# A change to a kernel

A Trainium2 kernel in raw Bass. Each change is traced through the code before it is run; then its result is given, and at the end why.

## The inputs

From the reference program:

~~~python
kernel_name = 'mk_dlrm_tower_d1_rec_r8_524a89'
~~~

The reference program's inputs, by name, type and shape:

~~~text
dense_ctx: float32 [512, 16]
ids: int32 [512, 39]
tbl_0: float32 [1250, 16]
tbl_1: float32 [1250, 16]
tbl_2: float32 [125000, 16]
tbl_3: float32 [1250, 16]
tbl_4: float32 [1250, 16]
tbl_5: float32 [125000, 16]
tbl_6: float32 [125000, 16]
tbl_7: float32 [12500, 16]
tbl_8: float32 [125000, 16]
tbl_9: float32 [1000, 16]
tbl_10: float32 [1000, 16]
tbl_11: float32 [125000, 16]
tbl_12: float32 [1000, 16]
tbl_13: float32 [1250, 16]
tbl_14: float32 [1000, 16]
tbl_15: float32 [12500, 16]
tbl_16: float32 [1250, 16]
tbl_17: float32 [125000, 16]
tbl_18: float32 [1000, 16]
tbl_19: float32 [12500, 16]
tbl_20: float32 [12500, 16]
tbl_21: float32 [12500, 16]
tbl_22: float32 [1000, 16]
tbl_23: float32 [12500, 16]
tbl_24: float32 [12500, 16]
tbl_25: float32 [1000, 16]
tbl_26: float32 [12500, 16]
tbl_27: float32 [1000, 16]
tbl_28: float32 [125000, 16]
tbl_29: float32 [1000, 16]
tbl_30: float32 [1000, 16]
tbl_31: float32 [1250, 16]
tbl_32: float32 [1000, 16]
tbl_33: float32 [1250, 16]
tbl_34: float32 [12500, 16]
tbl_35: float32 [1250, 16]
tbl_36: float32 [1250, 16]
tbl_37: float32 [1000, 16]
tbl_38: float32 [12500, 16]
W_top1: float32 [400, 512]
b_top1: float32 [512]
W_top2: float32 [512, 256]
b_top2: float32 [256]
W_top3: float32 [256, 1]
L0_rec_w0: float32 [1521, 128]
L0_rec_w1: float32 [4992, 128]
L0_rec_w2: float32 [4992, 128]
L0_rec_b0: float32 [128]
L0_rec_b1: float32 [128]
L0_rec_b2: float32 [128]
~~~

## The kernel

This version passes the check below. Parts that the changes do not touch are left out, as marked.

~~~python
import concourse.bass as bass
import numpy as np
from concourse import mybir
from contextlib import ExitStack
FIELDS = 39
EMB = 16
BATCH = 512
UNITS = 128
TOP1, TOP2 = 512, 256
CB = 32
CHUNKS = BATCH // CB
ROWS = CB * EMB
COLS = 128
TILES = ROWS // COLS
GATHERS = 10
SLOT_FIELDS = 128 // CB
LAST_SLOTS = FIELDS * CB - (GATHERS - 1) * 128
OFFSETS = (FIELDS + 1) // 2
PER_TILE = 128 // FIELDS
PAIR_OFFSETS = list(range(2, OFFSETS))
PAIR_TILES = len(PAIR_OFFSETS) // PER_TILE
PAIR_ROWS = PER_TILE * FIELDS
EXTRA = 128 - PAIR_ROWS
EXTRA_PAIRS = [(0, 0, 1, FIELDS - 1), (2, 2 * EXTRA, 2 * EXTRA + 1, 2 * EXTRA - 1)]
SQUARES = PAIR_TILES
PAIR_GROUPS = [[0, 1], [2, 3], [4, 5], [6]]
NP = len(PAIR_GROUPS)
PICKED = 3
SCRATCH_FIELDS = FIELDS + 5 * SLOT_FIELDS
DMA_SCRATCH = 4096
PER_BANK = 4
A_BANKS = 5
BANKS = -(-FIELDS // PER_BANK)
D_BANKS = BANKS - A_BANKS
A_FIELDS = A_BANKS * PER_BANK - 1
D_FIELDS = FIELDS - A_FIELDS
ADDS = A_BANKS - 1
LEFT = (D_FIELDS - 3, D_FIELDS - 2)
TOTAL = (D_FIELDS - 4) % PER_BANK
MERGES = 3
A_RING, D_RING = 2, 3
SUMS = 5
LEAD = 7
PATTERN = ["D", "A"] * 5
JOBS = []
for _it in range(CHUNKS + 1):
    JOBS += [(1, _it, _q) for _q in range(TILES)] if _it < CHUNKS else []
    JOBS += [(2, _it - 1, _q) for _q in range(TILES)] if _it else []
NJ = len(JOBS)
JOB_AT = {j: n for n, j in enumerate(JOBS)}
def step_at(it, q):
    return JOB_AT[(1, it, q) if q < TILES else (2, it - 1, q - TILES)]
FINISHES = [(0, 0, None, None), (0, 1, (0, 3), (0, 16)), (1, 0, (step_at(1, 0), 3), (step_at(1, 1), 0))]
for _it in range(1, CHUNKS + 1):
    if _it >= 2:
        _q = 0 if _it < CHUNKS else TILES
        FINISHES.append((2, _it - 2, (step_at(_it, _q), 3), (step_at(_it, _q + 1), 3)))
    if _it < CHUNKS - 1:
        FINISHES.append((0, _it + 1, (step_at(_it, 3), 0), (step_at(_it, 3), 14)))
    if _it < CHUNKS:
        FINISHES.append((1, _it, (step_at(_it, 4), 3), (step_at(_it, 5), 3 if _it < CHUNKS - 1 else 1)))
FINISHES.append((2, CHUNKS - 1, None, None))
FINISH_NO = {(k, c): f for f, (k, c, _, _) in enumerate(FINISHES)}
NORMS = [([(0, 0)], None, None, None), ([(0, 1)], (1, 1), (1, 0), (1, 4)),
         ([(1, 0)], (step_at(1, 1), 3), (step_at(1, 1), 1), (step_at(1, 1), 9))]
for _it in range(1, CHUNKS + 1):
    if _it < CHUNKS - 1:
        NORMS.append(([(0, _it + 1)], (step_at(_it, 4), 1), (step_at(_it, 4), 0), (step_at(_it, 4), 6)))
    _items = [(1, _it)] if _it < CHUNKS else []
    _items += [(2, _it - 2)] if _it >= 2 else []
    if _it == CHUNKS - 1:
        NORMS.append((_items, (step_at(_it, 5), 4), (step_at(_it, 5), 1), (step_at(_it, 5), 9)))
    else:
        NORMS.append((_items, (step_at(_it, 5), 7), (step_at(_it, 5), 3), (step_at(_it, 6), 2)))
NORMS.append(([(2, CHUNKS - 1)], None, None, None))
HALVES_AT = {}
for _b, (_items, _, _, _at) in enumerate(NORMS):
    for _k, _c in _items:
        if _at and _k < 2:
            if _c == (1 if _k == 0 else 0):
                HALVES_AT[_k + 1, _c] = (1, 3) if _k == 0 else (step_at(1, 1), 4)
            else:
                HALVES_AT[_k + 1, _c] = (step_at(_c - 1, 5), 0) if _k == 0 else \
                    (step_at(_c, 6), 1) if _c < CHUNKS - 1 else (step_at(_c, 5), 3)
NORM_NO = {item: b for b, (items, _, _, _) in enumerate(NORMS) for item in items}
PAIRS_AT, SQUARES_AT, PAIR_MATMULS_AT = {}, {}, {}
for _c in range(1, CHUNKS):
    _it = _c - 1
    if _it == 0:
        _made = []
        _summed = {(0, 0): [0, 1], (0, 2): [2, 3], (0, 4): [4, 5], (0, 6): [6]}
    else:
        _first = (step_at(_it, 0), 2) if _it == 1 else (step_at(_it - 1, 7), 12)
        _made = [_first, (step_at(_it, 0), 12), (step_at(_it, 1), 12 if _it > 1 else 17), (step_at(_it, 2), 5)]
        _summed = {(step_at(_it, 0), 5): [0], (step_at(_it, 0), 8): [1], (step_at(_it, 1), 1): [2],
                   (step_at(_it, 1), 4): [3], (step_at(_it, 2), 1): [4], (step_at(_it, 2), 4): [5],
                   (step_at(_it, 2), 8): [6]}
    if _it:
        SQUARES_AT[step_at(_it, 1), 3] = _c
    PAIRS_AT.update({at: (_c, p) for p, at in enumerate(_made)})
    PAIR_MATMULS_AT.update({at: (_c, tiles) for at, tiles in _summed.items()})
TURNS_AT = {((0, 4) if _c == 1 else (step_at(_c - 1, 3), 2)): _c for _c in range(1, CHUNKS)}
TURN_COPIES_AT = {((0, 2) if _c == 1 else (step_at(_c - 1, 3), 1)): _c for _c in range(1, CHUNKS)}
W_LOADS = {1: [(0, 16), (16, 28), (28, 39)], 2: [(0, 14), (14, 27), (27, 39)]}
W_PIECES = {1: [(0, 16), (16, 28), (28, 39)], 2: [(0, 7), (7, 14), (14, 21), (21, 27), (27, 33), (33, 39)]}
GATHERS_BEFORE = 7
# ... lines 107 to 109 left out
CTX_ROWS = 2 * 32 + EMB
CTX_STEP = step_at(5, 0)
TOP_AT = {(NJ - 1, 2): 0, (NJ - 1, 4): 1, (NJ - 1, 6): 2}
FEATURE_AT = [0, BATCH, 2 * BATCH + CB]
def cin_kernel(nc, idx_in, base_in, table, ctx_t, w0a, w0b, w1, w2, b0, b1, b2,
               w_top1, b_top1, w_top2, b_top2, w_top3, out):
    f32, f32r, i32 = mybir.dt.float32, mybir.dt.float32r, mybir.dt.int32
    ALU, ACT, AX = mybir.AluOpType, mybir.ActivationFunctionType, mybir.AxisListType
    F32_MAX = float(np.finfo(np.float32).max)
    scratch = nc.dram_tensor("x_scratch", [CHUNKS, SCRATCH_FIELDS * CB, EMB], f32, kind="Internal").ap()
    with ExitStack() as ctx:
        def sb(name, shape, dt=f32):
            return ctx.enter_context(nc.sbuf_tensor(name, shape, dt))
        def pb(name):
            return ctx.enter_context(nc.psum_tensor(name, [128, 512], f32))
        def sem(name):
            return ctx.enter_context(nc.semaphore(name))
        ids_sb = sb("ids_sb", [128, CHUNKS * GATHERS], i32)
        base_sb = sb("base_sb", [128, GATHERS], i32)
        idx = sb("idx", [128, 2, GATHERS], i32)
        gathered = sb("gathered", [128, 2, GATHERS, EMB])
        x_pairs = sb("x_pairs", [128, PAIR_TILES + 2, ROWS])
        x_rot = x_pairs[:, 0:PAIR_TILES, :]
        x_reps = [x_pairs[:, PAIR_TILES + i, :] for i in range(2)]
        x_rep = x_reps[0]
        z0 = sb("z0", [128, PAIR_TILES + 1, ROWS])
        w0_sb = sb("w0_sb", [128, PAIR_TILES + 1, UNITS])
        z0s = sb("z0s", [PAIR_ROWS, ROWS], f32r)
        w0s = sb("w0s", [PAIR_ROWS, UNITS], f32r)
        low_rows = sb("low_rows", [128, 2])
        ones = sb("ones", [128, 128])
        identity = sb("identity", [128, 128])
        w_raw = {k: sb(f"w{k}_raw", [128, FIELDS, UNITS]) for k in (1, 2)}
        w_hi = {k: sb(f"w{k}_hi", [128, FIELDS, UNITS], f32r) for k in (1, 2)}
        w_lo = {k: sb(f"w{k}_lo", [128, FIELDS, UNITS], f32r) for k in (1, 2)}
        t = sb("t", [128, 3, ROWS])
        squares = sb("squares", [128, ROWS])
        dsum = sb("dsum", [128, 3, CB])
        ssq = sb("ssq", [128, 3, CB])
        root = sb("root", [128, 3, CB])
        r_first = sb("r_first", [128, 3, CB])
        h = sb("h", [128, FEATURE_AT[2] + BATCH])
        prev = sb("prev", [128, 2, ROWS])
        prev_hi = {k: sb(f"prev{k}_hi", [128, 2, ROWS], f32r) for k in (1, 2)}
        prev_lo = {k: sb(f"prev{k}_lo", [128, 2, ROWS], f32r) for k in (1, 2)}
        x_col = sb("x_col", [128, 3, TILES, FIELDS + 1])
        sums = sb("sums", [128, SUMS, PER_BANK, UNITS])
        scaled = sb("scaled", [128, A_BANKS - 1, PER_BANK, UNITS])
        twice = scaled[0:FIELDS, 0, 0, 0:2 * FIELDS]
        turns = scaled[0:FIELDS, 1, 0:PICKED, :]
        w0b_sb = scaled[:, 2:4, :, :].rearrange("p a i u -> p (a i) u")[:, 0:PAIR_TILES, :]
        bias = sb("bias", [128, 3])
        top1c_sb = sb("top1c_sb", [CTX_ROWS, TOP1], f32r)
# ... lines 163 to 191 left out
        w_hi_made = {k: sem(f"w{k}_hi_made") for k in (1, 2)}
        w_lo_made = {k: sem(f"w{k}_lo_made") for k in (1, 2)}
        ones_made = sem("ones_made")
        identity_made = sem("identity_made")
# ... lines 196 to 198 left out
        x_squared = sem("x_squared")
        squares_hi_made = sem("squares_hi_made")
        twice_made = sem("twice_made")
        turns_made = sem("turns_made")
        picked = sem("picked")
        pairs_made = sem("pairs_made")
        pairs_summed = sem("pairs_summed")
        x_turn_done = sem("x_turn_done")
        x_col_made = sem("x_col_made")
        a_ready = sem("a_ready")
        a_scaled = sem("a_scaled")
        a_added = sem("a_added")
        d_ready = sem("d_ready")
        d_added = sem("d_added")
        merged = sem("merged")
        turn_done = sem("turn_done")
        biased = sem("biased")
        squared = sem("squared")
        values_summed = sem("values_summed")
        squares_summed = sem("squares_summed")
        norm_done = sem("norm_done")
        root_done = sem("root_done")
        root_tried = sem("root_tried")
        prev_first_made = sem("prev_first_made")
        prev_first_hi_made = sem("prev_first_hi_made")
# ... lines 224 to 234 left out
        top_bias_loaded = sem("top_bias_loaded")
        h1_ps = sem("h1_ps")
        h1_done = sem("h1_done")
        h2_ps = sem("h2_ps")
        h2_done = sem("h2_done")
        y_ps = sem("y_ps")
        y_done = sem("y_done")
        y_stored = sem("y_stored")
        PAIR_LOADS = [2 * PER_TILE + 3, 2 * PER_TILE + 3, PER_TILE, 0]
        NOT_LOADED = [PER_TILE + 2, 1, 0, 0]
        R_STEPS = 4
        TOP_LOADS = 2 * 3 + 2
        def a_fields_of(a):
            return min(PER_BANK, A_FIELDS - a * PER_BANK)
        def d_fields_of(d):
            return min(PER_BANK, D_FIELDS - d * PER_BANK)
        def d_count(n, d):
            return n * D_FIELDS + min(PER_BANK * (d + 1), D_FIELDS)
        def gathered_by(c):
            return 16 * GATHERS * (c // 2 + 1)
        def x_of(c, q, m):
            return x_col[:, c % 3, q, m:m + 1]
        def load_rows(queue, c, p, to, first, dims):
            rows = scratch[c, :, :].rearrange("(m b) e -> m (b e)", b=CB)
            at = rows[first:first + 1, :]
            queue.dma_start(to, bass.AP(at.tensor, at.offset, dims + [[1, ROWS]])).then_inc(pairs_loaded[p], 16)
        def load_reps(queue, c, p):
            for kk in range(PER_TILE):
                load_rows(queue, c, p, x_reps[p][kk * FIELDS:(kk + 1) * FIELDS, :], 0, [[ROWS, FIELDS]])
            load_rows(queue, c, p, x_reps[p][PAIR_ROWS:128, :], EXTRA_PAIRS[p][1], [[2 * ROWS, EXTRA]])
        def load_partners(queue, c, p):
            tiles = [i for i in PAIR_GROUPS[p] if c or i >= PICKED]
            if tiles:
                for kk in range(PER_TILE):
                    load_rows(queue, c, p, x_rot[kk * FIELDS:(kk + 1) * FIELDS, tiles[0]:tiles[0] + len(tiles), :],
                              PAIR_OFFSETS[PER_TILE * tiles[0] + kk], [[ROWS, FIELDS], [PER_TILE * ROWS, len(tiles)]])
            if p < 2:
                tile, _, *partners = EXTRA_PAIRS[p]
                for i, partner in enumerate(partners):
                    if tile + i in tiles:
                        load_rows(queue, c, p, x_rot[PAIR_ROWS:128, tile + i, :], partner, [[2 * ROWS, EXTRA]])
        def pairs_landed(c, p):
            return 16 * ((c + 1) * PAIR_LOADS[p] - NOT_LOADED[p])
        raws = {1: w1, 2: w2}
        def load_raw(queue, k, part):
            lo, hi = W_LOADS[k][part]
            queue.dma_start(w_raw[k][:, lo:hi, :], raws[k][:, lo:hi, :]).then_inc(w_loaded[k][part], 16)
        def bdim(ap):
            return ap.rearrange("p (b e) -> p b e", e=EMB)
        def feature_columns(items):
            k, c = items[0]
            first = h[:, FEATURE_AT[k] + c * CB:FEATURE_AT[k] + (c + 1) * CB]
            ats = [FEATURE_AT[k] + c * CB for k, c in items]
            steps = {b - a for a, b in zip(ats, ats[1:])} or {CB}
            assert len(steps) == 1
            return bass.AP(first.tensor, first.offset, [first.ap[0], [steps.pop(), len(items)], [1, CB]])
        block = ctx.enter_context(nc.Block())
        @block.gpsimd
        def _(pool):
            def make_rows(c):
                nc.gpsimd.tensor_tensor(out=idx[:, c % 2, :], in0=ids_sb[:, c * GATHERS:(c + 1) * GATHERS],
                                        in1=base_sb[:, :], op=ALU.add).then_inc(idx_made, 1)
            def start_chunk(c):
                if c >= 2:
                    pool.wait_ge(scratch_stored, (c - 1) * 48)
                pool.wait_ge(idx_made, c + 1)
            def gather(c, j):
                n = 128 if j < GATHERS - 1 else LAST_SLOTS
                nc.gpsimd.indirect_dma_start(
                    out=gathered[0:n, c % 2, j, :], out_offset=None, in_=table[:, :],
                    in_offset=bass.IndirectOffsetOnAxis(ap=idx[0:n, c % 2, j:j + 1], axis=0)
                ).then_inc(gather_done[c % 2], 16)
                if j == GATHERS // 2 and 1 <= c < CHUNKS - 1:
                    pool.wait_ge(gather_done[(c - 1) % 2], gathered_by(c - 1))
                    make_rows(c + 1)
            def add_bank(at):
                n, a = divmod(at, A_BANKS)
                if n >= NJ or a == 0:
                    return
                pool.wait_ge(a_scaled, at + 1)
                if a > 1:
                    pool.wait_ge(a_added, ADDS * n + a - 1)
                w = a_fields_of(a)
                nc.gpsimd.tensor_tensor(out=sums[:, n % SUMS, 0:w, :], in0=sums[:, n % SUMS, 0:w, :],
                                        in1=scaled[:, a - 1, 0:w, :], op=ALU.add).then_inc(a_added, 1)
            def low(k, c):
                pool.wait_ge(prev_hi_made[k], c + 1)
                nc.gpsimd.tensor_tensor(out=prev_lo[k][:, c % 2, :], in0=prev[:, k - 1, :],
                                        in1=prev_hi[k][:, c % 2, :].bitcast(f32),
                                        op=ALU.subtract).then_inc(prev_lo_made[k], 1)
            nc.gpsimd.memset(ones[:, :], 1.0).then_inc(ones_made, 1)
            pool.wait_ge(ones_made, 1)
            nc.gpsimd.affine_select(out=identity[:, :], in_=ones[:, :], pattern=[[-1, 128]], base=0,
                                    channel_multiplier=1, compare_op=ALU.is_equal,
                                    fill=0.0).then_inc(identity_made, 1)
            nc.gpsimd.memset(low_rows[:, :], -1.0).then_inc(low_rows_set, 1)
            for step, (col, base, sign) in enumerate(((0, -2 * FIELDS, 1), (1, -FIELDS, 1), (1, 2 * FIELDS - 1, -1))):
                pool.wait_ge(low_rows_set, step + 1)
                nc.gpsimd.affine_select(out=low_rows[:, col:col + 1], in_=low_rows[:, col:col + 1], pattern=[[0, 1]],
                                        base=base, channel_multiplier=sign, compare_op=ALU.is_ge,
                                        fill=0.0).then_inc(low_rows_set, 1)
            pool.wait_ge(ids_loaded, 32)
            make_rows(0)
            make_rows(1)
            start_chunk(0)
            for j in range(GATHERS):
                gather(0, j)
            start_chunk(1)
            for j in range(GATHERS):
                gather(1, j)
            start_chunk(2)
            for j in range(GATHERS_BEFORE):
                gather(2, j)
            for at in range(LEAD):
                add_bank(at)
            for n in range(NJ):
                k, c, q = JOBS[n]
                it, place = (c, q) if k == 1 else (c + 1, q + TILES)
                per_step = 3 if it == 0 else 2
                first = place * per_step if it + 2 < CHUNKS else GATHERS
                if it == 0:
                    first += GATHERS_BEFORE
                elif it + 2 < CHUNKS and place == 0:
                    start_chunk(it + 2)
                for a in range(A_BANKS):
                    add_bank(A_BANKS * n + LEAD + a)
                    if 1 <= a <= per_step and first + a - 1 < GATHERS:
                        gather(it + 2, first + a - 1)
                    for item, at in HALVES_AT.items():
                        if at == (n, a):
                            low(*item)
        @block.sync
        def _(sp):
            def store_chunk(c):
                g = gathered[:, c % 2, :, :]
                dst = scratch[c, :, :]
                full = (GATHERS - 1) * 128
                sp.wait_ge(gather_done[c % 2], gathered_by(c))
                sp.dma_start(dst[0:full, :].rearrange("(j p) e -> p j e", p=128),
                             g[:, 0:GATHERS - 1, :]).then_inc(scratch_stored, 16)
                sp.dma_start(dst[full:full + LAST_SLOTS, :].rearrange("(j p) e -> p j e", p=LAST_SLOTS),
                             g[0:LAST_SLOTS, GATHERS - 1:GATHERS, :]).then_inc(scratch_stored, 16)
                sp.dma_start(dst[FIELDS * CB:SCRATCH_FIELDS * CB, :].rearrange("(j p) e -> p j e", p=128),
                             g[:, 0:5, :]).then_inc(scratch_stored, 16)
# ... lines 379 to 381 left out
            for c in range(CHUNKS):
# ... lines 383 to 396 left out
                if c == 4:
                    sp.wait_ge(w_lo_made[1], len(W_PIECES[1]))
                    sp.wait_ge(w_lo_made[2], len(W_PIECES[2]))
                    sp.wait_ge(ctx_cleared, 1)
                    for row in range(0, CTX_ROWS, 32):
# ... lines 402 to 411 left out
        def _(act):
            def split_high(k, piece):
                lo, hi = W_PIECES[k][piece]
                part = [first <= lo < last for first, last in W_LOADS[k]].index(True)
                act.wait_ge(w_loaded[k][part], 16)
                nc.scalar.activation(w_hi[k][:, lo:hi, :], w_raw[k][:, lo:hi, :], ACT.Copy).then_inc(w_hi_made[k], 1)
            def scale_bank(at):
                n, a = divmod(at, A_BANKS)
                if n >= NJ:
                    return
                k, c, q = JOBS[n]
                act.wait_ge(a_ready, at + 1)
                if a == 0:
                    if n >= SUMS:
                        act.wait_ge(turn_done, n - SUMS + 1)
                    to = sums[:, n % SUMS, :, :]
                else:
                    if n >= 1:
                        act.wait_ge(a_added, ADDS * (n - 1) + a)
                    to = scaled[:, a - 1, :, :]
                for i in range(a_fields_of(a)):
                    op = nc.scalar.activation(to[:, i, :], bank_a[at % A_RING][:, i * UNITS:(i + 1) * UNITS], ACT.Copy,
                                              scale=x_of(c, q, a * PER_BANK + i))
                op.then_inc(a_scaled, 1)
            def copy_x(c):
                act.wait_ge(x_turn_done, c + 1)
                if c >= 3:
                    act.wait_ge(d_added, d_count(JOB_AT[2, c - 3, TILES - 1], D_BANKS - 1))
                nc.scalar.activation(x_col[:, c % 3, :, :], x_turned.rearrange("p (q m) -> p q m", m=FIELDS + 1),
                                     ACT.Copy).then_inc(x_col_made, 1)
            def square_x(c):
                act.wait_ge(pairs_loaded[0], pairs_landed(c, 0))
                if c:
                    act.wait_ge(pairs_made, c * NP)
                    act.wait_ge(pairs_summed, c)
                nc.scalar.activation(z0[0:PAIR_ROWS, SQUARES, :], x_rep[0:PAIR_ROWS, :],
                                     ACT.Square).then_inc(x_squared, 1)
                act.wait_ge(x_squared, c + 1)
                nc.scalar.activation(z0s[:, :], z0[0:PAIR_ROWS, SQUARES, :], ACT.Copy).then_inc(squares_hi_made, 1)
# ... lines 451 to 468 left out
            def roots(b):
                ks = [k for k, _ in NORMS[b][0]]
                act.wait_ge(norm_done, b + 1)
                act.wait_ge(root_tried, 1)
                if b:
                    act.wait_ge(r_step, b * R_STEPS)
                nc.scalar.activation(root[:, ks[0]:ks[-1] + 1, :],
                                     norm2[:, ks[0] * CB:(ks[-1] + 1) * CB].rearrange("p (k b) -> p k b", b=CB),
                                     ACT.Sqrt).then_inc(root_done, 1)
            def high(k, c):
                act.wait_ge(prev_made[k], c + 1)
                nc.scalar.activation(prev_hi[k][:, c % 2, :], prev[:, k - 1, :],
                                     ACT.Copy).then_inc(prev_hi_made[k], 1)
# ... lines 482 to 498 left out
            act.wait_ge(twice_made, 1)
            def turned_by(first, dims):
                at = twice[:, first:]
                return bass.AP(at.tensor, at.offset, [at.ap[0]] + dims)
# ... lines 503 to 520 left out
            for p in range(1, NP - 1):
                load_partners(act, 0, p)
            act.wait_ge(bias_loaded, 48)
            copy_x(0)
            square_x(0)
            finish(0, 0)
            roots(0)
            act.wait_ge(prev_first_made, 1)
            nc.scalar.activation(prev_hi[1][:, 0, 0:COLS], prev[:, 0, 0:COLS], ACT.Copy).then_inc(prev_first_hi_made, 1)
            act.wait_ge(prev_made[1], 1)
            nc.scalar.activation(prev_hi[1][:, 0, COLS:ROWS], prev[:, 0, COLS:ROWS],
                                 ACT.Copy).then_inc(prev_hi_made[1], 1)
            for at in range(LEAD):
                scale_bank(at)
                if at == LEAD - 2:
                    square_x(1)
            for n in range(NJ):
                for a in range(A_BANKS):
                    scale_bank(A_BANKS * n + LEAD + a)
                    if (n, a) in W2_HIGH_AT:
                        split_high(2, W2_HIGH_AT[n, a])
                    if (n, a) in TURN_COPIES_AT:
                        copy_x(TURN_COPIES_AT[n, a])
                    if (n, a) in SQUARES_AT:
                        square_x(SQUARES_AT[n, a])
                    if (n, a) == (CTX_STEP, 1):
                        act.wait_ge(top_loaded, TOP_LOADS * 16)
                        nc.scalar.activation(ctx_sb[:, :], ctx_raw, ACT.Copy).then_inc(ctx_hi_made, 1)
                    if (n, a) == (CTX_STEP, 2):
                        nc.scalar.activation(top1c_sb[:, :], top1c_raw, ACT.Copy).then_inc(ctx_hi_made, 1)
                    for b, (_, _, at, _) in enumerate(NORMS):
                        if at == (n, a):
                            roots(b)
                    for k, c, at, _ in FINISHES:
                        if at == (n, a):
                            finish(k, c)
# ... lines 557 to 574 left out
        def _(pe):
            def three_terms(bank, k, c, q, m, count):
                at = slice(q * COLS, (q + 1) * COLS)
                lo, hi = prev_lo[k][:, c % 2, at], prev_hi[k][:, c % 2, at]
                to = bank[:, 0:count * UNITS]
                w_h = w_hi[k][:, m:m + count, :].rearrange("p m u -> p (m u)")
                w_l = w_lo[k][:, m:m + count, :].rearrange("p m u -> p (m u)")
                nc.tensor.matmul(to, lo, w_h, start=True, stop=False)
                nc.tensor.matmul(to, hi, w_l, start=False, stop=False)
                return nc.tensor.matmul(to, hi, w_h, start=False, stop=True)
            def bank_for_act(at):
                n, a = divmod(at, A_BANKS)
                if n >= NJ:
                    return
                k, c, q = JOBS[n]
                if n == 0:
                    m = a * PER_BANK
                    pe.wait_ge(w_lo_made[1], 1 + sum(m >= lo for lo, _ in W_PIECES[1][1:]))
                if (k, c, q) == (2, 0, 0) and a == 0:
                    pe.wait_ge(w_lo_made[2], len(W_PIECES[2]))
                if n == 0 and a == 0:
                    pe.wait_ge(prev_first_lo_made, 1)
                elif a == 0 and q == (1 if (k, c) == (1, 0) else 0):
                    pe.wait_ge(prev_lo_made[k], c + 1)
                if at >= A_RING:
                    pe.wait_ge(a_scaled, at - A_RING + 1)
                three_terms(bank_a[at % A_RING], k, c, q, a * PER_BANK, a_fields_of(a)).then_inc(a_ready, 1)
            def bank_for_dve(n, d):
                k, c, q = JOBS[n]
                at = D_BANKS * n + d
                if n == 0:
                    pe.wait_ge(w_lo_made[1], len(W_PIECES[1]))
                if at >= D_RING:
                    was, bank = divmod(at - D_RING, D_BANKS)
                    if bank == D_BANKS - 1:
                        pe.wait_ge(merged, MERGES * (was + 1))
                    else:
                        pe.wait_ge(d_added, d_count(was, bank))
                three_terms(bank_d[at % D_RING], k, c, q, A_FIELDS + d * PER_BANK,
                            d_fields_of(d)).then_inc(d_ready, 1)
            def turn_sums(n):
                k, c, q = JOBS[n]
                pe.wait_ge(merged, MERGES * (n + 1))
                if q == 0 and n >= TILES:
                    k, c, _ = JOBS[n - 1]
                    pe.wait_ge(squared, FINISH_NO[k, c] + 1)
                nc.tensor.transpose(turned[:, q * COLS:(q + 1) * COLS], sums[:, n % SUMS, TOTAL, :],
                                    identity[:, :]).then_inc(turn_done, 1)
            def turn_x(c):
                pe.wait_ge(pairs_loaded[0], pairs_landed(c, 0))
                if c:
                    pe.wait_ge(x_col_made, c)
                if begun["norms"]:
                    pe.wait_ge(h_ready, begun["norms"])
                begun["turns"] += 1
                for q in range(TILES):
                    op = nc.tensor.transpose(x_turned[:, q * (FIELDS + 1):(q + 1) * (FIELDS + 1)],
                                             x_rep[0:FIELDS + 1, q * COLS:(q + 1) * COLS],
                                             identity[0:FIELDS + 1, 0:FIELDS + 1])
                op.then_inc(x_turn_done, 1)
            def pair_matmul(c, tile):
                group = [p for p in range(NP) if tile in PAIR_GROUPS[p]][0]
                if tile == 0 and c:
                    pe.wait_ge(squared, FINISH_NO[0, c - 1] + 1)
                if tile == PAIR_GROUPS[group][0]:
                    pe.wait_ge(pairs_made, c * NP + group + 1)
                rows = 128 if tile <= EXTRA_PAIRS[-1][0] + 1 else PAIR_ROWS
                if tile == SQUARES:
                    nc.tensor.matmul(acc0[:, :], w0s[:, :], z0s[:, :], start=False, stop=True).then_inc(pairs_summed, 1)
                else:
                    nc.tensor.matmul(acc0[:, :], w0_sb[0:rows, tile, :], z0[0:rows, tile, :],
                                     start=(tile == 0), stop=False)
            def norms(b):
                items = NORMS[b][0]
                ks = [k for k, _ in items]
                pe.wait_ge(squares_summed, max(FINISH_NO[item] for item in items) + 1)
                if b:
                    pe.wait_ge(h_ready, b)
                pe.wait_ge(x_col_made, begun["turns"])
                begun["norms"] += 1
                nc.tensor.matmul(norm2[:, ks[0] * CB:(ks[-1] + 1) * CB], ones[:, :],
                                 ssq[:, ks[0]:ks[-1] + 1, :].rearrange("p k b -> p (k b)"),
                                 start=True, stop=True).then_inc(norm_done, 1)
            def pick(tile):
                nc.tensor.matmul(bank_d[tile][:, :], turns[:, tile, :], x_rep[0:FIELDS, :],
                                 start=True, stop=True).then_inc(picked, 1)
            def keep_busy(count):
                for _ in range(count):
                    nc.tensor.matmul(turned[:, :], ones[:, :], w_raw[1][:, 0:4, :].rearrange("p m u -> p (m u)"),
                                     start=True, stop=True)
# ... lines 665 to 671 left out
            pe.wait_ge(turns_made, 2 * PICKED)
            pe.wait_ge(pairs_loaded[0], pairs_landed(0, 0))
            for tile in range(PICKED):
                pick(tile)
            turn_x(0)
            pe.wait_ge(w0_folded, 1)
            pe.wait_ge(w0s_made, 1)
            for tile in range(PAIR_TILES + 1):
                pair_matmul(0, tile)
            keep_busy(2)
            norms(0)
            keep_busy(2)
            for at in range(LEAD):
                bank_for_act(at)
            N1, N2 = TOP1 // 128, TOP2 // 128
            tops = [acc0, bank_a[0], bank_a[1], bank_d[0]]
            feats = [(top1c_sb, ctx_sb[:, :])] + \
                    [(top1_sb[:, k, :], h[:, FEATURE_AT[k]:FEATURE_AT[k] + BATCH]) for k in range(3)]
            def top1(n, k):
                w, x = feats[k]
                return nc.tensor.matmul(tops[n][:, :], w[:, n * 128:(n + 1) * 128], x, start=(k == 0), stop=(k == 3))
            for n in range(NJ):
                d = a = 0
                for place, whose in enumerate(PATTERN):
                    if whose == "D":
                        bank_for_dve(n, d)
                        d += 1
                    else:
                        bank_for_act(A_BANKS * n + LEAD + a)
                        a += 1
                    if place == 5 and n:
                        turn_sums(n - 1)
                    if (n, place) in TOP_AT:
                        pe.wait_ge(top_loaded, TOP_LOADS * 16)
                        pe.wait_ge(ctx_made, 2)
                        pe.wait_ge(h_ready, len(NORMS) - 2)
                        pe.wait_ge(squared, FINISH_NO[0, CHUNKS - 1] + 1)
                        top1(0, TOP_AT[n, place])
                    if (n, place) in TURNS_AT:
                        turn_x(TURNS_AT[n, place])
                    if (n, place) in PAIR_MATMULS_AT:
                        c, tiles = PAIR_MATMULS_AT[n, place]
                        for tile in tiles:
                            pair_matmul(c, tile)
                    for b, (_, at, _, _) in enumerate(NORMS):
                        if at == (n, place):
                            norms(b)
            pe.wait_ge(a_scaled, A_BANKS * NJ)
            for k in range(3):
                top1(1, k)
# ... lines 722 to 724 left out
            norms(len(NORMS) - 1)
            pe.wait_ge(d_added, NJ * D_FIELDS)
            for k in range(3):
                top1(3, k)
            pe.wait_ge(h_ready, len(NORMS))
            for n in range(N1):
                top1(n, 3).then_inc(h1_ps, 1)
# ... lines 732 to 745 left out
        def _(dve):
            def split_low(k, piece):
                lo, hi = W_PIECES[k][piece]
                dve.wait_ge(w_hi_made[k], piece + 1)
                nc.vector.tensor_tensor(out=w_lo[k][:, lo:hi, :], in0=w_raw[k][:, lo:hi, :],
                                        in1=w_hi[k][:, lo:hi, :].bitcast(f32),
                                        op=ALU.subtract).then_inc(w_lo_made[k], 1)
            def make_pairs(c, p):
                tiles = PAIR_GROUPS[p]
                count = len(tiles)
                if p == NP - 1:
                    dve.wait_ge(squares_hi_made, c + 1)
                    nc.vector.scalar_tensor_tensor(out=z0s[:, :], in0=z0s[:, :].bitcast(f32),
                                                   scalar=low_rows[0:PAIR_ROWS, 0:1], in1=z0[0:PAIR_ROWS, SQUARES, :],
                                                   op0=ALU.mult, op1=ALU.add).then_inc(pairs_made, 1)
                    return
                dve.wait_ge(pairs_loaded[p], pairs_landed(c, p))
# ... lines 763 to 765 left out
                if c == 0 and p < 2:
# ... lines 767 to 771 left out
                    mult.then_inc(pairs_made, 1)
                    return
                nc.vector.tensor_tensor(out=z0[0:rows, tiles[0]:tiles[0] + count, :],
                                        in0=x_reps[min(p, 1)][0:rows, :].unsqueeze(1).to_broadcast([rows, count, ROWS]),
                                        in1=x_rot[0:rows, tiles[0]:tiles[0] + count, :],
                                        op=ALU.mult).then_inc(pairs_made, 1)
            def taken(n, u):
                d, i = divmod(u, PER_BANK)
                return bank_d[(D_BANKS * n + d) % D_RING][:, i * UNITS:(i + 1) * UNITS]
            def add_field(n, u):
                k, c, q = JOBS[n]
                d, i = divmod(u, PER_BANK)
                if i == 0:
                    dve.wait_ge(d_ready, D_BANKS * n + d + 1)
                if u < PER_BANK:
                    dve.wait_ge(a_added, ADDS * (n + 1))
                elif u < D_FIELDS - 1:
                    dve.wait_ge(d_added, n * D_FIELDS + u + 1 - PER_BANK)
                else:
                    dve.wait_ge(merged, MERGES * n + 1)
                total = sums[:, n % SUMS, TOTAL if u == D_FIELDS - 1 else u % PER_BANK, :]
                nc.vector.scalar_tensor_tensor(
                    out=taken(n, u) if u in LEFT else total, in0=taken(n, u), scalar=x_of(c, q, A_FIELDS + u),
                    in1=total, op0=ALU.mult, op1=ALU.add).then_inc(d_added, 1)
            def merge(n, step):
                first, second = LEFT
                total = sums[:, n % SUMS, TOTAL, :]
                other = sums[:, n % SUMS, (D_FIELDS - 1) % PER_BANK, :]
                if step == 0:
                    dve.wait_ge(d_added, n * D_FIELDS + first + 1)
                    out, in0, in1 = total, taken(n, first), total
                elif step == 1:
                    dve.wait_ge(d_added, n * D_FIELDS + second + 1)
                    out, in0, in1 = taken(n, second), taken(n, second), other
                else:
                    dve.wait_ge(d_added, (n + 1) * D_FIELDS)
                    dve.wait_ge(merged, MERGES * n + 2)
                    out, in0, in1 = total, taken(n, second), total
                nc.vector.tensor_tensor(out=out, in0=in0, in1=in1, op=ALU.add).then_inc(merged, 1)
            def sum_values(k, c):
                dve.wait_ge(biased, FINISH_NO[k, c] + 1)
                nc.vector.tensor_reduce(dsum[:, k, :], bdim(t[:, k, :]), AX.X, ALU.add).then_inc(values_summed, 1)
            def sum_squares(k, c):
                dve.wait_ge(squared, FINISH_NO[k, c] + 1)
                nc.vector.tensor_reduce(ssq[:, k, :], bdim(squares[:, :]), AX.X, ALU.add).then_inc(squares_summed, 1)
            def span_of(b):
                ks = [k for k, _ in NORMS[b][0]]
                return slice(ks[0], ks[-1] + 1)
            def reciprocal_step(b, step):
# ... lines 821 to 826 left out
                if step == 1:
                    sq = norm2[:, s.start * CB:s.stop * CB].rearrange("p (k b) -> p k b", b=CB)
                    nc.vector.scalar_tensor_tensor(out=r[:, s, :], in0=sq, scalar=F32_MAX, in1=r_first[:, s, :],
                                                   op0=ALU.min, op1=ALU.mult).then_inc(r_step, 1)
                if step == 2:
                    nc.vector.scalar_tensor_tensor(out=r[:, s, :], in0=r[:, s, :], scalar=-0.5, in1=r_first[:, s, :],
                                                   op0=ALU.mult, op1=ALU.mult).then_inc(r_step, 1)
                if step == 3:
                    nc.vector.scalar_tensor_tensor(out=r[:, s, :], in0=r[:, s, :], scalar=1.5, in1=r_first[:, s, :],
                                                   op0=ALU.add, op1=ALU.mult).then_inc(r_step, 1)
            def features(b):
                s = span_of(b)
                dve.wait_ge(r_step, (b + 1) * R_STEPS)
                dve.wait_ge(values_summed, max(FINISH_NO[item] for item in NORMS[b][0]) + 1)
                nc.vector.tensor_tensor(out=feature_columns(NORMS[b][0]), in0=r[:, s, :], in1=dsum[:, s, :],
                                        op=ALU.mult).then_inc(h_ready, 1)
            def make_prev(b, k, c):
                dve.wait_ge(r_step, (b + 1) * R_STEPS)
                if c:
                    dve.wait_ge(prev_lo_made[k], c)
                if c >= 2:
                    dve.wait_ge(d_ready, D_BANKS * (JOB_AT[k, c - 2, TILES - 1] + 1))
                nc.vector.tensor_tensor(out=bdim(prev[:, k - 1, :]), in0=bdim(t[:, k - 1, :]),
                                        in1=r[:, k - 1, :].unsqueeze(2).to_broadcast([128, CB, EMB]),
                                        op=ALU.mult).then_inc(prev_made[k], 1)
# ... lines 852 to 856 left out
            nc.vector.tensor_tensor(out=w0_sb[:, 0:PAIR_TILES, :], in0=w0_sb[:, 0:PAIR_TILES, :],
                                    in1=w0b_sb[:, :, :], op=ALU.add).then_inc(w0_folded, 1)
            dve.wait_ge(w0s_hi_made, 1)
            dve.wait_ge(low_rows_set, 4)
            nc.vector.scalar_tensor_tensor(out=w0s[:, :], in0=w0s[:, :].bitcast(f32), scalar=low_rows[0:PAIR_ROWS, 1:2],
                                           in1=w0_sb[0:PAIR_ROWS, SQUARES, :], op0=ALU.mult,
                                           op1=ALU.add).then_inc(w0s_made, 1)
            dve.wait_ge(gather_done[0], gathered_by(0))
            for piece in range(len(W_PIECES[1])):
# ... lines 866 to 873 left out
            def first_prev(columns, made):
                examples = slice(columns.start // EMB, columns.stop // EMB)
                count = examples.stop - examples.start
                nc.vector.tensor_tensor(out=bdim(prev[:, 0, columns]), in0=bdim(t[:, 0, columns]),
                                        in1=r[:, 0, examples].unsqueeze(2).to_broadcast([128, count, EMB]),
                                        op=ALU.mult).then_inc(made, 1)
            def first_low(columns, made):
                nc.vector.tensor_tensor(out=prev_lo[1][:, 0, columns], in0=prev[:, 0, columns],
                                        in1=prev_hi[1][:, 0, columns].bitcast(f32),
                                        op=ALU.subtract).then_inc(made, 1)
# ... lines 884 to 895 left out
            def clear_ctx():
                dve.wait_ge(w_lo_made[1], len(W_PIECES[1]))
                nc.vector.memset(w_raw[1][0:96, 12:20, :], 0.0).then_inc(ctx_cleared, 1)
            def split_ctx(at):
                dve.wait_ge(ctx_hi_made, at + 1)
                dve.wait_ge(lows_of_made, 3)
                out, raw = ((ctx_sb, ctx_raw), (top1c_sb, top1c_raw))[at]
                nc.vector.scalar_tensor_tensor(out=out[:, :], in0=out[:, :].bitcast(f32),
                                               scalar=lows_of[0:CTX_ROWS, at:at + 1], in1=raw,
                                               op0=ALU.mult, op1=ALU.add).then_inc(ctx_made, 1)
            for n in range(NJ):
                for u in range(D_FIELDS):
# ... lines 908 to 942 left out
def kernel(**inputs):
    import concourse.bacc as bacc
    from concourse.bass_utils import run_bass_kernel_spmd
    def lay(a):
        return np.ascontiguousarray(a)
# ... lines 948 to 950 left out
    def slots(a):
        a = a.reshape(CHUNKS, CB, FIELDS).transpose(0, 2, 1)
        a = np.concatenate([a, np.zeros((CHUNKS, slot_fields - FIELDS, CB), a.dtype)], axis=1)
        a = a.reshape(CHUNKS, GATHERS, SLOT_FIELDS * CB)
        return lay(a.transpose(2, 0, 1).reshape(128, CHUNKS * GATHERS))
# ... lines 956 to 975 left out
    def units_first(w):
        return lay(w.reshape(FIELDS, UNITS, UNITS).transpose(1, 0, 2))
# ... lines 978 to 996 left out
    args = [nc.dram_tensor(f"in_{name}", a.shape, mybir.dt.from_np(a.dtype), kind="ExternalInput").ap()
            for name, a in arrays.items()]
    args.append(nc.dram_tensor("scores", (1, BATCH), mybir.dt.float32, kind="ExternalOutput").ap())
# ... lines 1000 to 1003 left out
~~~

## The check

Each version is built for the chip and then run in the instruction-level simulator with its race detector on. The run must end, and the outputs must be finite and agree with the reference within bounds. A version can fail by a data race, a semaphore race, a deadlock, NaN or inf, wrong values, a read of memory that it has not written, or a refusal by the build. The simulator fills memory that was never written with NaN and refuses most reads of bytes that still belong to an earlier tile. The race detector takes semaphore waits and drains, with what follows from them, as order. Queue order serves between TensorE's matmuls and transposes, except in the row-tile case below; on another engine it does not order a compute instruction's write after an earlier compute instruction's read, whatever the distance. It also counts as data races, when nothing orders them, two engines on one PSUM bank and 32-partition quadrant, reads included; two matmuls from different row tiles of one tiling mode into one bank and quadrant; and two Pool instructions in which different Q7 cores both read or both write the same 16 partitions, the cores being counted from each operand's start partition. A wait on an engine's compute instruction covers its earlier compute instructions. Most reads of SBUF or PSUM bytes last written under another tensor's name are refused, padding included.

## Change 1, to the kernel above

~~~diff
--- before.py
+++ after.py
@@ -34,13 +34,12 @@
 D_BANKS = BANKS - A_BANKS
 A_FIELDS = A_BANKS * PER_BANK - 1
 D_FIELDS = FIELDS - A_FIELDS
-ADDS = A_BANKS - 1
 LEFT = (D_FIELDS - 3, D_FIELDS - 2)
 TOTAL = (D_FIELDS - 4) % PER_BANK
 MERGES = 3
 A_RING, D_RING = 2, 3
 SUMS = 5
-LEAD = 7
+LEAD, FAR_LEAD = 7, 13
 PATTERN = ["D", "A"] * 5
 JOBS = []
 for _it in range(CHUNKS + 1):
@@ -48,6 +47,28 @@
     JOBS += [(2, _it - 1, _q) for _q in range(TILES)] if _it else []
 NJ = len(JOBS)
 JOB_AT = {j: n for n, j in enumerate(JOBS)}
+FAR_FROM, FAR_TO = 11, NJ - 12
+LEADS = [min(max(LEAD, LEAD + n - 5), FAR_LEAD, max(LEAD, FAR_LEAD + FAR_TO - n)) for n in range(NJ + 1)]
+FAR_ADDS = {1: A_BANKS, 2: A_BANKS + 1}
+def is_far(n):
+    return FAR_FROM <= n <= FAR_TO
+def a_first(n):
+    return A_BANKS * n + LEADS[n]
+def a_count(n):
+    return a_first(n + 1) - a_first(n) if n + 1 < NJ else A_BANKS
+ADDS_BEHIND = {at: [] for at in range(A_BANKS * NJ)}
+for _n in range(NJ):
+    for _a in range(1, A_BANKS):
+        if not is_far(_n):
+            ADDS_BEHIND[A_BANKS * _n + _a].append((_n, _a))
+        elif _a in FAR_ADDS:
+            ADDS_BEHIND[A_BANKS * _n + A_BANKS - 1 + FAR_ADDS[_a]].append((_n, _a))
+ADDED = {}
+for _at in range(A_BANKS * NJ):
+    for _add in ADDS_BEHIND[_at]:
+        ADDED[_add] = len(ADDED) + 1
+def added_all(n):
+    return ADDED[n, max(FAR_ADDS) if is_far(n) else A_BANKS - 1]
 def step_at(it, q):
     return JOB_AT[(1, it, q) if q < TILES else (2, it - 1, q - TILES)]
 FINISHES = [(0, 0, None, None), (0, 1, (0, 3), (0, 16)), (1, 0, (step_at(1, 0), 3), (step_at(1, 1), 0))]
@@ -56,7 +77,7 @@
         _q = 0 if _it < CHUNKS else TILES
         FINISHES.append((2, _it - 2, (step_at(_it, _q), 3), (step_at(_it, _q + 1), 3)))
     if _it < CHUNKS - 1:
-        FINISHES.append((0, _it + 1, (step_at(_it, 3), 0), (step_at(_it, 3), 14)))
+        FINISHES.append((0, _it + 1, (step_at(_it, 3), 0), (step_at(_it, 3), 8)))
     if _it < CHUNKS:
         FINISHES.append((1, _it, (step_at(_it, 4), 3), (step_at(_it, 5), 3 if _it < CHUNKS - 1 else 1)))
 FINISHES.append((2, CHUNKS - 1, None, None))
@@ -65,7 +86,7 @@
          ([(1, 0)], (step_at(1, 1), 3), (step_at(1, 1), 1), (step_at(1, 1), 9))]
 for _it in range(1, CHUNKS + 1):
     if _it < CHUNKS - 1:
-        NORMS.append(([(0, _it + 1)], (step_at(_it, 4), 1), (step_at(_it, 4), 0), (step_at(_it, 4), 6)))
+        NORMS.append(([(0, _it + 1)], (step_at(_it, 3), 9), (step_at(_it, 4), 0), (step_at(_it, 4), 4)))
     _items = [(1, _it)] if _it < CHUNKS else []
     _items += [(2, _it - 2)] if _it >= 2 else []
     if _it == CHUNKS - 1:
@@ -80,8 +101,8 @@
             if _c == (1 if _k == 0 else 0):
                 HALVES_AT[_k + 1, _c] = (1, 3) if _k == 0 else (step_at(1, 1), 4)
             else:
-                HALVES_AT[_k + 1, _c] = (step_at(_c - 1, 5), 0) if _k == 0 else \
-                    (step_at(_c, 6), 1) if _c < CHUNKS - 1 else (step_at(_c, 5), 3)
+                HALVES_AT[_k + 1, _c] = (step_at(_c - 1, 4), 3) if _k == 0 else \
+                    (step_at(_c, 7), 0) if _c < CHUNKS - 1 else (step_at(_c, 5), 3)
 NORM_NO = {item: b for b, (items, _, _, _) in enumerate(NORMS) for item in items}
 PAIRS_AT, SQUARES_AT, PAIR_MATMULS_AT = {}, {}, {}
 for _c in range(1, CHUNKS):
@@ -139,7 +160,14 @@
         low_rows = sb("low_rows", [128, 2])
         ones = sb("ones", [128, 128])
         identity = sb("identity", [128, 128])
-        w_raw = {k: sb(f"w{k}_raw", [128, FIELDS, UNITS]) for k in (1, 2)}
+        used = 28
+        with ExitStack() as first_life:
+            w_raw = {k: first_life.enter_context(nc.sbuf_tensor(f"w{k}_raw", [128, FIELDS, UNITS], f32)) for k in (1, 2)}
+        scaled_odd = []
+        for k in (1, 2):
+            sb(f"raw_rows{k}", [128, used, UNITS])
+            scaled_odd.append(sb(f"scaled_odd{k}", [128, 2, PER_BANK, UNITS]))
+            sb(f"raw_rest{k}", [128, FIELDS - used - 2 * PER_BANK, UNITS])
         w_hi = {k: sb(f"w{k}_hi", [128, FIELDS, UNITS], f32r) for k in (1, 2)}
         w_lo = {k: sb(f"w{k}_lo", [128, FIELDS, UNITS], f32r) for k in (1, 2)}
         t = sb("t", [128, 3, ROWS])
@@ -208,6 +236,7 @@
         a_ready = sem("a_ready")
         a_scaled = sem("a_scaled")
         a_added = sem("a_added")
+        pair_added = sem("pair_added")
         d_ready = sem("d_ready")
         d_added = sem("d_added")
         merged = sem("merged")
@@ -244,6 +273,15 @@
         NOT_LOADED = [PER_TILE + 2, 1, 0, 0]
         R_STEPS = 4
         TOP_LOADS = 2 * 3 + 2
+        def scaled_of(n, a):
+            if n < FAR_FROM or n % 2 == 0:
+                return scaled[:, a - 1, :, :]
+            return scaled_odd[(a - 1) // 2][:, (a - 1) % 2, :, :]
+        def pair_of(n, a):
+            first = scaled[:, a - 1:a + 1, :, :] if n % 2 == 0 else scaled_odd[(a - 1) // 2][:, :, :, :]
+            return first.rearrange("p a i u -> p (a i u)")[:, 0:(PER_BANK + a_fields_of(A_BANKS - 1)) * UNITS]
+        def pairs_added_by(n):
+            return 16 * (n - FAR_FROM + 1)
         def a_fields_of(a):
             return min(PER_BANK, A_FIELDS - a * PER_BANK)
         def d_fields_of(d):
@@ -307,16 +345,23 @@
                 if j == GATHERS // 2 and 1 <= c < CHUNKS - 1:
                     pool.wait_ge(gather_done[(c - 1) % 2], gathered_by(c - 1))
                     make_rows(c + 1)
-            def add_bank(at):
+            def add_banks(at):
+                if at >= A_BANKS * NJ:
+                    return
                 n, a = divmod(at, A_BANKS)
-                if n >= NJ or a == 0:
-                    return
-                pool.wait_ge(a_scaled, at + 1)
-                if a > 1:
-                    pool.wait_ge(a_added, ADDS * n + a - 1)
-                w = a_fields_of(a)
-                nc.gpsimd.tensor_tensor(out=sums[:, n % SUMS, 0:w, :], in0=sums[:, n % SUMS, 0:w, :],
-                                        in1=scaled[:, a - 1, 0:w, :], op=ALU.add).then_inc(a_added, 1)
+                if is_far(n) and a == A_BANKS - 1:
+                    pool.wait_ge(a_scaled, at + 1)
+                    nc.gpsimd.dma_start(pair_of(n, 1), pair_of(n, 3), accum_op=ALU.add).then_inc(pair_added, 16)
+                for n, a in ADDS_BEHIND[at]:
+                    if is_far(n):
+                        pool.wait_ge(pair_added, pairs_added_by(n))
+                    else:
+                        pool.wait_ge(a_scaled, at + 1)
+                    if a > 1:
+                        pool.wait_ge(a_added, ADDED[n, a - 1])
+                    w = PER_BANK if is_far(n) else a_fields_of(a)
+                    nc.gpsimd.tensor_tensor(out=sums[:, n % SUMS, 0:w, :], in0=sums[:, n % SUMS, 0:w, :],
+                                            in1=scaled_of(n, a)[:, 0:w, :], op=ALU.add).then_inc(a_added, 1)
             def low(k, c):
                 pool.wait_ge(prev_hi_made[k], c + 1)
                 nc.gpsimd.tensor_tensor(out=prev_lo[k][:, c % 2, :], in0=prev[:, k - 1, :],
@@ -345,8 +390,8 @@
             start_chunk(2)
             for j in range(GATHERS_BEFORE):
                 gather(2, j)
-            for at in range(LEAD):
-                add_bank(at)
+            for at in range(LEADS[0]):
+                add_banks(at)
             for n in range(NJ):
                 k, c, q = JOBS[n]
                 it, place = (c, q) if k == 1 else (c + 1, q + TILES)
@@ -356,10 +401,12 @@
                     first += GATHERS_BEFORE
                 elif it + 2 < CHUNKS and place == 0:
                     start_chunk(it + 2)
-                for a in range(A_BANKS):
-                    add_bank(A_BANKS * n + LEAD + a)
-                    if 1 <= a <= per_step and first + a - 1 < GATHERS:
-                        gather(it + 2, first + a - 1)
+                begin = 1 if n < FAR_FROM else 3
+                for a in range(max(a_count(n), A_BANKS)):
+                    if a < a_count(n):
+                        add_banks(a_first(n) + a)
+                    if begin <= a < begin + per_step and first + a - begin < GATHERS:
+                        gather(it + 2, first + a - begin)
                     for item, at in HALVES_AT.items():
                         if at == (n, a):
                             low(*item)
@@ -426,9 +473,15 @@
                         act.wait_ge(turn_done, n - SUMS + 1)
                     to = sums[:, n % SUMS, :, :]
                 else:
-                    if n >= 1:
-                        act.wait_ge(a_added, ADDS * (n - 1) + a)
-                    to = scaled[:, a - 1, :, :]
+                    was = n - 1 if n < FAR_FROM else n - 2
+                    if n == FAR_FROM:
+                        act.wait_ge(w_lo_made[1], len(W_PIECES[1]))
+                        act.wait_ge(w_lo_made[2], len(W_PIECES[2]))
+                    elif is_far(was) and a > max(FAR_ADDS):
+                        act.wait_ge(pair_added, pairs_added_by(was))
+                    elif was >= 0:
+                        act.wait_ge(a_added, ADDED[was, a] if (was, a) in ADDED else added_all(was))
+                    to = scaled_of(n, a)
                 for i in range(a_fields_of(a)):
                     op = nc.scalar.activation(to[:, i, :], bank_a[at % A_RING][:, i * UNITS:(i + 1) * UNITS], ACT.Copy,
                                               scale=x_of(c, q, a * PER_BANK + i))
@@ -530,13 +583,14 @@
             act.wait_ge(prev_made[1], 1)
             nc.scalar.activation(prev_hi[1][:, 0, COLS:ROWS], prev[:, 0, COLS:ROWS],
                                  ACT.Copy).then_inc(prev_hi_made[1], 1)
-            for at in range(LEAD):
+            for at in range(LEADS[0]):
                 scale_bank(at)
-                if at == LEAD - 2:
+                if at == LEADS[0] - 2:
                     square_x(1)
             for n in range(NJ):
-                for a in range(A_BANKS):
-                    scale_bank(A_BANKS * n + LEAD + a)
+                for a in range(max(a_count(n), A_BANKS)):
+                    if a < a_count(n):
+                        scale_bank(a_first(n) + a)
                     if (n, a) in W2_HIGH_AT:
                         split_high(2, W2_HIGH_AT[n, a])
                     if (n, a) in TURN_COPIES_AT:
@@ -681,7 +735,7 @@
             keep_busy(2)
             norms(0)
             keep_busy(2)
-            for at in range(LEAD):
+            for at in range(LEADS[0]):
                 bank_for_act(at)
             N1, N2 = TOP1 // 128, TOP2 // 128
             tops = [acc0, bank_a[0], bank_a[1], bank_d[0]]
@@ -697,8 +751,10 @@
                         bank_for_dve(n, d)
                         d += 1
                     else:
-                        bank_for_act(A_BANKS * n + LEAD + a)
-                        a += 1
+                        until = a + 1 if place < len(PATTERN) - 1 else a_count(n)
+                        while a < until:
+                            bank_for_act(a_first(n) + a)
+                            a += 1
                     if place == 5 and n:
                         turn_sums(n - 1)
                     if (n, place) in TOP_AT:
@@ -784,7 +840,7 @@
                 if i == 0:
                     dve.wait_ge(d_ready, D_BANKS * n + d + 1)
                 if u < PER_BANK:
-                    dve.wait_ge(a_added, ADDS * (n + 1))
+                    dve.wait_ge(a_added, added_all(n))
                 elif u < D_FIELDS - 1:
                     dve.wait_ge(d_added, n * D_FIELDS + u + 1 - PER_BANK)
                 else:
~~~

### Trace

1. The diff, hunk by hunk.
 - Constants: `ADDS` goes and `FAR_LEAD` = 13 arrives. `LEADS`, `FAR_FROM, FAR_TO`, `ADDS_BEHIND`, `ADDED` and `added_all` re-time the A-bank work.
 - Schedule tables: the finish of (0, it+1), its norm and `HALVES_AT` move earlier or later by a few places.
 - SBUF: `w_raw` gets a short life; `scaled_odd` lies over its rows 28..35.
 - Semaphore `pair_added` is new. `scaled_of`, `pair_of` and `pairs_added_by` pick operands and counts.
 - Pool: `add_banks` with an accumulating DMA; gathers move to places 3 and 4 from job 11.
 - ACT: the waits before writing `scaled` change. ACT, PE and Pool loops use `a_first` and `a_count`.
 - DVE: the first add of a job waits for `added_all(n)`.

2. Constants. A_BANKS is 5, A_FIELDS 19, and bank 4 holds 3 fields. TILES is 4, CHUNKS 16, so NJ = 4·16 + 4·16 = 128 and FAR_TO = 116. `LEADS` is 7 through n=5, rises to 13 at n=11, stays 13 to n=116, then falls to 7 at n=122. `a_count` is 6 in the rise, 5 in the middle, 4 in the fall. In PE, place 9 runs `while a < until`, so 6 banks give two there and 4 give none. At n=127 `a_count` is 5 and banks past 639 return at `n >= NJ` or `at >= A_BANKS * NJ`. The counts agree on all three engines.

3. Shapes and space. `pair_of` flattens two banks and takes 7·128 = 896 floats, 3584 bytes per partition. For even n, [0:2] += [2:4] of `scaled`; for odd n, the two `scaled_odd` tensors. Bank 4's unwritten fourth field is cut off, and the Pool add then takes 4 written fields of banks 1 and 2. An accumulating DMA must come from GpSimd by the Trainium skill's DMA page, and `nc.gpsimd.dma_start(..., accum_op=ALU.add)` does. The overlay is 28·512 + 4096 + 3·512 = 19968 bytes, equal to one `w_raw`, so space does not grow.

4. Does `scaled_odd` overwrite live weights? Its first writes are at n=11, a=1..4, each behind `act.wait_ge(w_lo_made[1], len(W_PIECES[1]))` and the same for 2. `split_low` is the last printed reader of rows 28..35. `clear_ctx` touches rows 12:20 and `keep_busy` rows 0:4. Other uses of the raw rows lie in left-out lines. ACT writes the new name before DMA or Pool reads it, so nothing printed fails.

5. Reuse of `scaled` slots. Job 12 has was=10, not far: `ADDED[10, a]` covers each slot. Job 13 has was=11: a=1,2 wait for the Pool adds (11,1) and (11,2); a=3,4 wait `pair_added` ≥ 16, the DMA being their only reader. Job 117 has was=115, the same form; job 119 has was=117, with plain `ADDED`. The slots are right provided the `pair_added` count means what it says. That is taken up in step 7.

6. Can the longer lead deadlock? In the middle, ACT's bank 5n+16 (job n+3, a=1) needs `ADDED[n+1, 1]`. That add sits behind bank 5(n+2)+4 = 5n+14, already scaled, and its DMA was issued behind 5n+9. Bank 5n+15 needs `turn_done` n-1, the transpose made in PE step n-1. DVE's wait for (n,2) sits behind bank 5n+10, inside the lead. PE's norm at (step 3, place 9) needs DVE at u=11 of step 3, whose D bank 2 came at place 4. Then roots come at (4,0), DVE at (4,4), Pool's `low` at (4,3), and PE first wants `prev_lo` at (5, place 5). The second half runs (6,2), then (7,0), needed at step 9 after the same start. No cycle appears in the printed lines; `finish` and ACT's call of `high` are left out.

7. How many DMAs are in flight on `pair_added`? In `add_banks` the DMA of job n is issued at bank 5n+4. `ADDS_BEHIND` puts (n,1) at 5n+4+5, which is bank 5(n+1)+4, and (n,2) one bank later. At that bank the code first runs `nc.gpsimd.dma_start(pair_of(n, 1), ...)` for job n+1, and only then `pool.wait_ge(pair_added, pairs_added_by(n))` for job n.
 First trip: bank 59 issues job 11's DMA, with no far add behind it. Bank 64 waits `a_scaled` ≥ 65, issues job 12's DMA, then waits `pair_added` ≥ 16 for job 11. By then up to 32 increments can arrive.
 Middle trip, n=60: bank 309 issues job 61's DMA and then waits for 16·50 = 800, while DMA 61 can take the sum toward 816.
 Last: bank 584 issues job 116's DMA before the wait for job 115. Bank 589 issues no further far DMA (job 117 is not far), so the wait there is for the final total.

8. Does any line order DMA 12 after DMA 11 completes? DMA 12 waits for ACT's bank 64 (job 12, a=4). Its slot wait has was=10, an ordinary `a_added`. In the middle, job n+1's banks 3 and 4 wait for `pairs_added_by(n-1)`, and banks 1 and 2 for adds of n-1. Pool's waits in `add_banks` between banks 5n+4 and 5n+9 are for adds of n-1, and its others there, for gathers, stores, index rows and `prev_hi_made`, do not follow DMA n. PE's `turn_sums` and DVE lag further behind. So DMA n is never known complete when DMA n+1 starts.

9. Does the queue save it? Both DMAs are issued by GpSimd, but the Trainium skill's DMA page says DMAs through one engine and queue are not ordered at completion. It also says that two DMAs in flight sharing a semaphore can fill each other's counts, since all 16 engines post +1 separately. With eight engines done with both DMAs and eight with neither, the count is 16 and the wait for job 11 passes while half of DMA 11 is outstanding.

10. What follows? The Pool add (11,1) could then read `scaled_odd` beside the accumulate, and ACT's `pair_added` wait at job 13 has the same weakness, because DMA 12 may already be counting. The underlying fault is the wait itself: increments of two unordered DMAs can meet it. The older DMA counts are different: `gather_done` alternates by chunk parity, and `start_chunk(c)` waits until chunk c-2 is stored.

11. Remaining places. Far Pool adds of neighbouring jobs use different `sums` slots, and `ADDED` follows issue order even at bank 589, where (116,1) precedes (117,4). PE's earlier norm still waits `x_col_made`, so later `a_ready` orders ACT's reads of `x_col`. Places 3 and 4, where gathers go from job 11, exist in every job, since the range is at least 5.

12. Weighing. Slots, shapes and lead close in the printed lines. The fault met first is the wait at bank 64, `pair_added` ≥ 16, with two unordered DMAs outstanding; it recurs on almost every far job. The forecast is a semaphore race. The data race on `scaled_odd` is only its consequence. A pass would require the check to treat same-queue DMA increments as ordered, which the cited page does not support.

Verdict before the run: it fails with a semaphore race (chance of passing: 22 in 100).

### Result

The version failed with a semaphore race.

~~~text
SemaphoreRace: Pool (I-329) waits for semaphore $139 pair_added >= 16, which can be met by Pool (I-325) (incremented it to 16) and also by Pool (I-327) (incremented it to 32): on hardware the wait may pass after either.
~~~

## Trying a fix

Steps 7 to 9 found this. I-325 is job 11's DMA, incrementing `pair_added` to 16; I-327 is job 12's, to 32; I-329 is bank 64's wait. One repair is one count per in-flight DMA; ACT's wait shares the slip. Parity keeps the overlap.

~~~diff
--- before.py
+++ after.py
@@ -237,5 +237,5 @@
         a_scaled = sem("a_scaled")
         a_added = sem("a_added")
-        pair_added = sem("pair_added")
+        pair_added = [sem(f"pair_added{i}") for i in range(2)]
         d_ready = sem("d_ready")
         d_added = sem("d_added")
@@ -282,5 +282,5 @@
             return first.rearrange("p a i u -> p (a i u)")[:, 0:(PER_BANK + a_fields_of(A_BANKS - 1)) * UNITS]
         def pairs_added_by(n):
-            return 16 * (n - FAR_FROM + 1)
+            return 16 * ((n - FAR_FROM) // 2 + 1)
         def a_fields_of(a):
             return min(PER_BANK, A_FIELDS - a * PER_BANK)
@@ -352,8 +352,9 @@
                 if is_far(n) and a == A_BANKS - 1:
                     pool.wait_ge(a_scaled, at + 1)
-                    nc.gpsimd.dma_start(pair_of(n, 1), pair_of(n, 3), accum_op=ALU.add).then_inc(pair_added, 16)
+                    nc.gpsimd.dma_start(pair_of(n, 1), pair_of(n, 3),
+                                        accum_op=ALU.add).then_inc(pair_added[n % 2], 16)
                 for n, a in ADDS_BEHIND[at]:
                     if is_far(n):
-                        pool.wait_ge(pair_added, pairs_added_by(n))
+                        pool.wait_ge(pair_added[n % 2], pairs_added_by(n))
                     else:
                         pool.wait_ge(a_scaled, at + 1)
@@ -479,5 +480,5 @@
                         act.wait_ge(w_lo_made[2], len(W_PIECES[2]))
                     elif is_far(was) and a > max(FAR_ADDS):
-                        act.wait_ge(pair_added, pairs_added_by(was))
+                        act.wait_ge(pair_added[was % 2], pairs_added_by(was))
                     elif was >= 0:
                         act.wait_ge(a_added, ADDED[was, a] if (was, a) in ADDED else added_all(was))
~~~

Jobs 11, 12 and 13 now wait for 16, 16 and 32, on alternating semaphores. Pool waits for DMA n before it issues DMA n+2, and that DMA also follows ACT's wait through `a_scaled`, so neither wait can be met early. The last waits, for jobs 115 and 116, are for 848. One semaphore more is used. The remaining risk is a fault hidden behind the first, likely in the moved schedule or left-out lines; a pass is favoured. Chance of passing: 82 in 100.

The patched version passed the check.

The pass confirms that one semaphore per parity removes the race and that the check finds no second fault behind it; the patched version was not run on a chip. The patch cures the fault: each wait now counts one chain of DMAs, in which Pool waits for each before issuing the next. DMAs of neighbouring jobs may still overlap, and nothing of the change is given up. ACT's wait, mended too, was not tested alone.

## Why change 1 failed

When DMAs share one semaphore, a wait that relies on its count to show which have landed is sound only if each increment that it does not count is ordered after the wait, or after the increments that it does count. The Trainium skill's DMA page gives the hardware ground: queue order does not order completions, and two DMAs in flight can fill each other's counts. Before the change these banks were added by Pool instructions alone, counted on `a_added` in issue order. A chip could compute wrong values: the same page reports stale reads from this pattern in one test program on trn2. This kernel on a chip: not run.

The trace in hindsight. Steps 7 and 8 decided it, and their counts hold when recomputed. Step 10 names `scaled_odd`, the buffer of job 11; even far jobs have the same exposure in `scaled`. Steps 4 and 6 rested partly on left-out lines (other users of the raw rows, `finish`, the call of `high`). The patched version's pass shows that the check finds no fault in the overlay, slot reuse or longer lead. The data race that step 12 calls a consequence is absent there, since each wait can then be met only by the DMAs that it counts.

To carry over. When a change starts DMAs that share one semaphore, check that each later DMA is ordered after every wait that does not count it, or after the DMAs that such a wait counts; if it is ordered after neither, the count does not tell which DMA has landed, and queue order does not help.
